# A change to a kernel

A Trainium2 kernel in raw Bass. Each change is traced through the code before it is run; then its result is given, and at the end why.

## The inputs

From the reference program:

~~~python
kernel_name = 'mk_adaln_d1_jaxref_r8_2eb056'
~~~

The reference program's inputs, by name, type and shape:

~~~text
L0_attn_x: float32 [2, 1024, 128]
L0_attn_W_dq: float32 [128, 32]
L0_attn_W_uq: float32 [32, 128]
L0_attn_W_dkv: float32 [128, 32]
L0_attn_W_uk: float32 [32, 128]
L0_attn_W_uv: float32 [32, 128]
L0_attn_W_o: float32 [128, 128]
L0_ffn_Wr1: float32 [128, 32]
L0_ffn_br1: float32 [32]
L0_ffn_Wr2: float32 [32, 8]
L0_ffn_br2: float32 [8]
L0_ffn_Ws1: float32 [128, 512]
L0_ffn_bs1: float32 [512]
L0_ffn_Ws2: float32 [512, 128]
L0_ffn_bs2: float32 [128]
L0_ffn_We1: float32 [8, 128, 512]
L0_ffn_be1: float32 [8, 512]
L0_ffn_We2: float32 [8, 512, 128]
L0_ffn_be2: float32 [8, 128]
L0_c: float32 [2, 128]
L0_wmod: float32 [128, 768]
~~~

## The kernel

This version passes the check below. Parts that the changes do not touch are left out, as marked.

~~~python
from contextlib import ExitStack
import concourse.bass as bass
from concourse import mybir
ALU = mybir.AluOpType
ACT = mybir.ActivationFunctionType
AX_X = mybir.AxisListType.X
F32 = mybir.dt.float32
BF16 = mybir.dt.bfloat16
U32 = mybir.dt.uint32
P = 128
LOWEST = -3.0e38
EPS = 1e-5
SLOTS = [0, 7, 1, 6, 2, 5, 3, 4]
HQ = 4
DK = 8
VW = 32
NEG_ROW = 96
CROSS = 72
def score_units():
    out = []
    for j in SLOTS:
        w = 1024 - P * j
        n = 1 if w > 512 else (2 if w > 256 else 4)
        pitch = 1024 // n if w > 256 or n == 1 else w
        out.append([(j, h, n, w, pitch) for h in range(0, HQ, n)])
    return out
def max_units():
    out = []
    for i in range(8):
        w = P * (i + 1)
        if w > 512:
            out += [(i, 0, 512, False, 0), (i, 512, w - 512, True, 1)]
        else:
            out.append((i, 0, w, True, 0))
    return out
def adaln_layer(nc, x, cT, wmod, wdqT, wdkvT, wuq, wuk, wuv, wo, wr1, br1, wr2, br2,
                ws1, ws2, bs2, we1, we2, be2, b1T, out):
    B, S, C = x.shape
    assert (B, S, C) == (2, 1024, 128)
    NT = B * S // P
    NE = we1.shape[0]
    FF = ws1.shape[1]
    NF = FF // P
    NQ = 16 // HQ
    T = B * NQ
    UNITS = score_units()
    NU = sum(len(u) for u in UNITS)
    UBASE = [sum(len(u) for u in UNITS[:s]) for s in range(9)]
    MAXU = [(h, *m) for h in range(HQ) for m in max_units()]
    NM = len(MAXU)
    AUX0 = NM + 1
    AUXN = NM + 3
    NLOAD = 12
    STEPS = 4
    with ExitStack() as ctx:
        def sb(name, shape, dt):
            return ctx.enter_context(nc.sbuf_tensor(name, shape, dt))
        def sem(name):
            return ctx.enter_context(nc.semaphore(name))
        sc = ctx.enter_context(nc.psum_tensor("sc", [P, 4, 512], F32))
        aux = ctx.enter_context(nc.psum_tensor("aux", [P, 2, 512], F32))
        oacc = ctx.enter_context(nc.psum_tensor("oacc", [P, 2, 512], F32))
# ... lines 63 to 75 left out
        ident = sb("ident", [P, P], F32)
        identb = sb("identb", [P, P], BF16)
        after = sb("after", [P, P], BF16)
        slab = sb("slab", [P, 512], F32)
# ... lines 80 to 84 left out
        gabs = sb("gabs", [P, 2, B, C], F32)
        gsgn = sb("gsgn", [P, 2, B, C], F32)
# ... lines 87 to 95 left out
        r1 = sb("r1", [P, 2, 512], F32)
        valt = sb("valt", [P, NT, C], F32)
        S1 = sb("S1", [P, 2, 2, HQ * S], BF16)
        S2 = sb("S2", [P, 2, 2, HQ * S], BF16)
        vb = sb("vb", [P, 2, 8, HQ, VW], F32)
        pr = sb("pr", [P, 2, HQ, S], F32)
        mxp = sb("mxp", [P, 2, HQ * 8, 2], F32)
        negm = sb("negm", [P, HQ * 8], F32)
        negr = sb("negr", [P, HQ * 8], F32)
        neg3 = sb("neg3", [P, 3, HQ * 8], BF16)
        negT = sb("negT", [96, P], BF16)
        osb = sb("osb", [P, 2, 512], F32)
        rden = sb("rden", [P, 2, 4, HQ], F32)
# ... lines 109 to 133 left out
        kd = nc.dram_tensor("k_parts", [T, HQ, 3, DK, S], BF16, kind="Internal").ap()
        qd = nc.dram_tensor("q_parts", [T, HQ, 3, DK, S], BF16, kind="Internal").ap()
        names = """x_in0 x_in1 w_in w2_in parts_out0 parts_out1 s1_in0 s1_in1 s2_in0 s2_in1 negrow y_out ew0 ew1
# ... lines 137 to 139 left out
            vb_ready pv_done o_done at_ready at_done pj_ready x2_done var2_ready std2_ready
# ... lines 141 to 146 left out
        s1_in = [s["s1_in0"], s["s1_in1"]]
        s2_in = [s["s2_in0"], s["s2_in1"]]
        ew = [s["ew0"], s["ew1"]]
        block = ctx.enter_context(nc.Block())
        QK = [(b, kq, half) for b in range(B) for kq in range(2) for half in range(2)]
        qk_bank = [sc[:, 2, :], sc[:, 3, :], oacc[:, 1, :]]
        @block.sync
        def _(sp):
# ... lines 155 to 162 left out
            def store_parts(b):
                for kq, dst in ((0, kd), (1, qd)):
                    for part in range(3):
                        done = 4 * b + 2 * kq + 2
                        sp.wait_ge((s["hi_ready"], s["mid_ready"], s["lo_ready"])[part], done)
                        sp.dma_start(
                            dst[NQ * b:NQ * b + NQ, :, part, :, :].rearrange("t h d n -> (t h) d n"),
                            parts[:, kq, part, b * S:(b + 1) * S]).then_inc(parts_out[b], 16)
            def load_s1(u, p):
                sp.wait_ge(parts_out[p], 96)
                sp.sem_inc(s["passed_s"], 1)
                kt = kd[bass.ds(NQ * p + u, 1)].rearrange("t h a d n -> (t h) a d n")
                qt = qd[bass.ds(NQ * p + u, 1)].rearrange("t h a d n -> (t h) a d n")
                for a in range(3):
                    sp.dma_start(S1[24 * a:24 * a + 24, p, 0, :].rearrange("r (h n) -> r h n", h=HQ),
                                 kt.rearrange("h b d n -> (b d) h n")).then_inc(s1_in[p], 16)
                    for b in range(3):
                        r = 24 * a + 8 * b
                        sp.dma_start(S1[r:r + 8, p, 1, :].rearrange("r (h n) -> r h n", h=HQ),
                                     qt[:, a, :, :].rearrange("h d n -> d h n")).then_inc(s1_in[p], 16)
            def copy_s2(p):
                for kq in range(2):
                    sp.dma_start(S2[0:CROSS, p, kq, :], S1[0:CROSS, p, kq, :]).then_inc(s2_in[p], 16)
            def neg_rows(p):
                sp.dma_start(S2[NEG_ROW:NEG_ROW + 3, p, 1, :].rearrange("r (s q) -> r s q", q=P),
                             negT[:, :]).then_inc(s["negrow"], 16)
            store_parts(0)
            load_s1(0, 0)
            sp.wait_ge(s1_in[0], 16 * NLOAD)
            sp.wait_ge(s["pad_ready"], 1)
            copy_s2(0)
            store_parts(1)
            load_s1(0, 1)
            sp.wait_ge(s["aux_free"], AUX0)
            neg_rows(0)
            def body(t, u, p, load, more):
                if load:
                    sp.wait_ge(s["aux_ready"], AUX0 + AUXN * t - 1)
                    sp.wait_ge(s2_in[p], 32 * u + 32)
                    load_s1(u + 1, p)
                if more:
                    sp.wait_ge(s1_in[1 - p], 16 * NLOAD * (u + p + 1))
                    sp.sem_inc(s["passed_s"], 1)
                    sp.wait_ge(s["score_ready"], NU * t + UBASE[1])
                    copy_s2(1 - p)
                    sp.wait_ge(s["aux_free"], AUX0 + AUXN * t + NM + 1)
                    neg_rows(1 - p)
            with sp.Fori(0, T // 2 - 1) as u:
                for p in range(2):
                    body(2 * u + p, u, p, True, True)
            body(T - 2, T // 2 - 1, 0, False, True)
            sp.wait_ge(s["score_ready"], NU * T)
            with sp.Fori(0, NE // 2) as u:
                for p in range(2):
                    e = 2 * u + p
                    sp.wait_ge(s["dn_ready"], STEPS * e + 1)
                    sp.sem_inc(s["passed_s"], 1)
# ... lines 220 to 231 left out
            def chained(ins):
                link[0] += 1
                ins.then_inc(s["chain_p"], 1)
                pool.wait_ge(s["chain_p"], link[0])
# ... lines 236 to 263 left out
            def split_max(v):
                pool.sem_inc(s["passed_p"], 1)
                pool.tensor_copy(neg3[:, 0, :], negm[:, :]).then_inc(s["chain_p"], 1)
                pool.wait_ge(s["chain_p"], v + 1)
                pool.tensor_tensor(negr[:, :], negm[:, :], neg3[:, 0, :], ALU.subtract).then_inc(s["chain_p"], 1)
                pool.wait_ge(s["chain_p"], v + 2)
                pool.sem_inc(s["passed_p"], 1)
                pool.tensor_copy(neg3[:, 1, :], negr[:, :]).then_inc(s["chain_p"], 1)
                pool.wait_ge(s["chain_p"], v + 3)
                pool.tensor_tensor(neg3[:, 2, :], negr[:, :], neg3[:, 1, :], ALU.subtract).then_inc(s["neg3_ready"], 1)
            def values(u, p):
                pool.wait_ge(s["v_done"], 4)
                src = valt[:, 8 * p:8 * p + 8, bass.ds(HQ * DK * u, HQ * DK)]
                pool.tensor_copy(vb[:, p, :, :, 0:DK],
                                 src.rearrange("p j (h d) -> p j h d", h=HQ)).then_inc(s["vb_ready"], 1)
# ... lines 279 to 282 left out
            def body(t, u, p):
                pool.wait_ge(s["pv_done"], 8 * t + 1)
                values(u + p, 1 - p)
                pool.wait_ge(s["negm_ready"], t + 2)
                split_max(base + 3 * t + 3)
# ... lines 288 to 301 left out
        def _(act):
            act.sem_inc(s["o_done"], 1)
# ... lines 304 to 308 left out
            def root(b):
                act.wait_ge(s["var_ready"], b + 1)
                act.activation(std[:, 8 * b:8 * b + 8], var[:, 8 * b:8 * b + 8], ACT.Sqrt).then_inc(s["std_ready"], 1)
            def h_out(g):
                act.wait_ge(s["xT_ready"], g + 1)
                if g == 0:
                    act.wait_ge(s["mod_done"], 1)
                act.activation(hT[:, 512 * g:512 * g + 512], sc[:, g % 2, :], ACT.Identity,
                               bias=modT[:, 0, g // 2:g // 2 + 1],
                               scale=scl[:, 0, g // 2:g // 2 + 1]).then_inc(s["hT_ready"], 1)
            def hi(n):
                b, kq, half = QK[n]
                act.wait_ge(s["qk_ready"], n + 1)
                act.activation(parts[:, kq, 0, b * S + 512 * half:b * S + 512 * half + 512], qk_bank[n % 3],
                               ACT.Copy).then_inc(s["hi_ready"], 1)
            def mid(n):
                b, kq, half = QK[n]
                act.wait_ge(s["r1_ready"], n + 1)
                act.activation(parts[:, kq, 1, b * S + 512 * half:b * S + 512 * half + 512], r1[:, n % 2, :],
                               ACT.Copy).then_inc(s["mid_ready"], 1)
            def v_out(g):
                act.wait_ge(s["v_ready"], g + 1)
                act.activation(
                    valt[:, 4 * g:4 * g + 4, :], aux[:, g % 2, :].rearrange("p (n c) -> p n c", n=4),
                    ACT.Copy).then_inc(s["v_done"], 1)
# ... lines 334 to 344 left out
            def exps(t, slot):
                for n, (j, h, nh, w, pitch) in enumerate(UNITS[slot]):
                    g = NU * t + UBASE[slot] + n
                    act.wait_ge(s["score_ready"], g + 1)
                    if n == 0:
                        if not isinstance(t, int) or 8 * t + slot > 1:
                            act.wait_ge(s["pv_done"], 8 * t + slot)
                    buf = (UBASE[slot] + n) % 2
                    src = sc[:, 2 * buf:2 * buf + 2, :].rearrange("p a c -> p (a c)")
                    src = src[:, 0:nh * pitch].rearrange("p (h c) -> p h c", h=nh)[:, :, 0:w]
                    act.activation(pr[:, slot % 2, h:h + nh, P * j:P * j + w], src, ACT.Exp,
                                   scale=float(DK) ** -0.5).then_inc(s["exp_done"], 1)
            def o_out(t, c, aux_before):
                act.wait_ge(s["pv_done"], 8 * t + 8 + c)
                if c == 0:
                    act.wait_ge(s["aux_ready"], aux_before)
                act.activation(osb[:, c, :], oacc[:, c, :], ACT.Copy).then_inc(s["o_done"], 1)
            exps(0, 0)
            def body(t, more):
                for slot in range(1, 8):
                    exps(t, slot)
                o_out(t, 0, AUX0 + AUXN * t)
                o_out(t, 1, None)
                if more:
                    exps(t + 1, 0)
            with act.Fori(0, T // 2 - 1) as u:
                for p in range(2):
                    body(2 * u + p, True)
            body(T - 2, True)
            body(T - 1, False)
            for g in range(4):
                act.wait_ge(s["at_ready"], g + 1)
                if g >= 2:
                    act.wait_ge(s["pj_ready"], g - 1)
                act.activation(aT[:, g % 2, :], sc[:, g, :], ACT.Copy).then_inc(s["at_done"], 1)
            act.wait_ge(s["var2_ready"], 1)
            act.activation(std[:, :], var[:, :], ACT.Sqrt).then_inc(s["std2_ready"], 1)
            for g in range(4):
                act.wait_ge(s["x2T_ready"], g + 1)
                act.activation(h2T[:, 512 * g:512 * g + 512], sc[:, g, :], ACT.Identity,
                               bias=modT[:, 3, g // 2:g // 2 + 1],
                               scale=scl[:, 1, g // 2:g // 2 + 1]).then_inc(s["h2T_ready"], 1)
                act.wait_ge(s["rt_ready"], g + 1)
                act.activation(r1T[0:32, 512 * g:512 * g + 512], aux[0:32, g % 2, :], ACT.Relu,
# ... lines 389 to 393 left out
            def silu(k, c, bias):
                for f in range(NF):
                    act.wait_ge(s["up_ready"], NF * k + f + 1)
                    if f == 0 and (not isinstance(k, int) or k >= 2):
                        act.wait_ge(s["dn_ready"], k - 1)
                    act.activation(sT[:, c % 2, f, 0:512], sc[:, f, :], ACT.Silu,
                                   bias=bias[:, f:f + 1]).then_inc(s["silu_done"], 1)
# ... lines 401 to 410 left out
        def _(dve):
            link = [0]
            def chained(ins):
                link[0] += 1
                ins.then_inc(s["chain_v"], 1)
                dve.wait_ge(s["chain_v"], link[0])
            def tile_stats(n):
                dve.bn_stats(stats[:, n, :], x_sb[:, n, :])
            def rstd(ns, wait):
                dve.wait_ge(*wait)
                chained(dve.reciprocal(rst[:, ns], std[:, ns]))
                chained(dve.tensor_tensor(nwt[:, ns], rst[:, ns], rst[:, ns], ALU.mult))
                chained(dve.tensor_tensor(nwt[:, ns], nwt[:, ns], var[:, ns], ALU.mult))
                chained(dve.tensor_scalar(nwt[:, ns], nwt[:, ns], -0.5, 1.5, ALU.mult, ALU.add))
                chained(dve.tensor_tensor(rst[:, ns], rst[:, ns], nwt[:, ns], ALU.mult))
            def aggregate(ns, done):
                ins = None
                for n in ns:
                    ins = dve.bn_stats(stats[:, n, :], x_sb[:, n, :])
                chained(ins)
                for n in ns:
                    ins = dve.bn_aggr(mv[:, n, :], stats[:, n, :])
                chained(ins)
                dve.tensor_scalar(var[:, ns[0]:ns[-1] + 1], mv[:, ns[0]:ns[-1] + 1, 1], EPS, None,
                                  ALU.add).then_inc(done, 1)
            def normalise(n, done):
                dve.tensor_scalar(xn[:, n, :], x_sb[:, n, :], mv[:, n, 0:1], rst[:, n:n + 1], ALU.subtract,
                                  ALU.mult).then_inc(done, 1)
# ... lines 439 to 463 left out
            def residue(n):
                b, kq, half = QK[n]
                dve.wait_ge(s["hi_ready"], n + 1)
                if n >= 2:
                    dve.wait_ge(s["lo_ready"], n - 1)
                dve.tensor_tensor(r1[:, n % 2, :], qk_bank[n % 3],
                                  parts[:, kq, 0, b * S + 512 * half:b * S + 512 * half + 512],
                                  ALU.subtract).then_inc(s["r1_ready"], 1)
# ... lines 472 to 480 left out
            def partial_maxima(a0, p):
                for k, (h, i, k0, w, diagonal, place) in enumerate(MAXU):
                    bank = aux[:, (a0[1] + k) % 2, 0:w]
                    at = mxp[:, p, 8 * h + i, place:place + 1]
                    dve.wait_ge(s["aux_ready"], a0[0] + k + 1)
                    if diagonal:
                        dve.sem_inc(s["passed_v"], 1)
                        ins = dve.tensor_tensor_reduce(bank, bank, slab[:, 512 - w:512], 1.0, LOWEST,
                                                       ALU.add, ALU.max, at)
                    else:
                        ins = dve.tensor_reduce(at, bank, AX_X, ALU.max)
                    ins.then_inc(s["aux_free"], 1)
                dve.wait_ge(s["aux_free"], a0[0] + NM)
            def maxima(p):
                dve.tensor_reduce(negm[:, :], mxp[:, p, :, :], AX_X, ALU.max, negate=True).then_inc(s["negm_ready"], 1)
            def neg_out(a, par):
                dve.wait_ge(s["aux_ready"], a + 1)
                dve.tensor_copy(negT[:, :], aux[0:96, par, 0:64].bitcast(BF16)).then_inc(s["aux_free"], 1)
            def attn_out(u, p, c, a, par, v):
                dve.wait_ge(s["aux_ready"], a + 1)
                ps = aux[:, par, :].rearrange("p (i h c) -> p i h c", i=4, h=HQ)
                dve.reciprocal(rden[:, c, :, :], ps[:, :, :, DK]).then_inc(s["chain_v"], 1)
                dve.wait_ge(s["chain_v"], v + 1)
                dst = attn[:, 8 * p + 4 * c:8 * p + 4 * c + 4, bass.ds(HQ * DK * u, HQ * DK)]
                dve.tensor_tensor(dst.rearrange("p i (h c) -> p i h c", h=HQ), ps[:, :, :, 0:DK],
                                  rden[:, c, :, :].unsqueeze(3).broadcast_to([P, 4, HQ, DK]),
                                  ALU.mult).then_inc(s["aux_free"], 1)
            dve.wait_ge(s["const_ready"], 5)
            partial_maxima((0, 0), 0)
            maxima(0)
            neg_out(NM, NM % 2)
            base = link[0]
            def body(t, u, p, more):
                a0 = AUX0 + AUXN * t
                par = (AUX0 + AUXN * p) % 2
                if more:
                    partial_maxima((a0, par), 1 - p)
                    dve.wait_ge(s["neg3_ready"], t + 1)
                    maxima(1 - p)
                    dve.wait_ge(s["negrow"], 16 * t + 16)
                    neg_out(a0 + NM, (par + NM) % 2)
                n = NM + 1 if more else 0
                for c in range(2):
                    attn_out(u, p, c, a0 + n + c, (par + n + c) % 2, base + 2 * t + c)
            with dve.Fori(0, T // 2 - 1) as u:
                for p in range(2):
                    body(2 * u + p, u, p, True)
            body(T - 2, T // 2 - 1, 0, True)
            body(T - 1, T // 2 - 1, 1, False)
            link[0] = base + 2 * T
            for g in range(4):
                dve.wait_ge(s["pj_ready"], g + 1)
                ins = dve.tensor_tensor(x_sb[:, 4 * g:4 * g + 4, :], oacc[:, g % 2, :].rearrange("p (n c) -> p n c", n=4),
                                        x_sb[:, 4 * g:4 * g + 4, :], ALU.add)
                ins.then_inc(s["x2_done"], 1)
            dve.wait_ge(s["x2_done"], 4)
            aggregate(list(range(NT)), s["var2_ready"])
            rstd(slice(0, NT), (s["std2_ready"], 1))
# ... lines 539 to 571 left out
            def down_bank(c):
                return oacc[:, c % 2, :].rearrange("p (n c) -> p n c", n=4)
# ... lines 574 to 603 left out
        def _(pe):
            pe.sem_inc(s["pv_done"], 1)
            pe.wait_ge(s["w_in"], 128)
# ... lines 607 to 620 left out
            def x_turn(g):
                if g >= 2:
                    pe.wait_ge(s["hT_ready"], g - 1)
                for i in range(4):
                    n = 4 * g + i
                    pe.wait_ge(s["xn_ready"], n + 1)
                    ins = pe.transpose(sc[:, g % 2, P * i:P * i + P], xn[:, n, :], ident[:, :])
                ins.then_inc(s["xT_ready"], 1)
            def project(n):
                b, kq, half = QK[n]
                pe.wait_ge(s["hT_ready"], 2 * b + half + 1)
                if n >= 3:
                    pe.wait_ge(s["r1_ready"], n - 2)
                pe.matmul(qk_bank[n % 3], wqkv[:, 1 - kq, :], hT[:, b * S + 512 * half:b * S + 512 * half + 512],
                          start=True, stop=True).then_inc(s["qk_ready"], 1)
            def project_v(g):
                if g >= 2:
                    pe.wait_ge(s["v_done"], g - 1)
                elif g == 1:
                    pe.wait_ge(s["mod_done"], 1)
                for i in range(4):
                    n = 4 * g + i
                    ins = pe.matmul(aux[:, g % 2, P * i:P * i + P], hT[:, P * n:P * n + P], wqkv[:, 2, :],
                                    start=True, stop=True)
                ins.then_inc(s["v_ready"], 1)
# ... lines 646 to 658 left out
            def max_scores(a0, par, p, units):
                for k in units:
                    h, i, k0, w, diagonal, place = MAXU[k]
                    a = a0 + k
                    if not isinstance(a, int) or a >= 2:
                        pe.wait_ge(s["aux_free"], a - 1)
                    ins = pe.matmul(aux[:, (par + k) % 2, 0:w], S1[0:CROSS, p, 1, S * h + P * i:S * h + P * i + P],
                                    S1[0:CROSS, p, 0, S * h + k0:S * h + k0 + w], start=True, stop=True)
                    ins.then_inc(s["aux_ready"], 1)
            def turn_max(a, par, n):
                pe.wait_ge(s["neg3_ready"], n)
                pe.wait_ge(s["aux_free"], a - 1)
                pe.transpose(aux[0:96, par, 0:64].bitcast(BF16), neg3[:, :, :].rearrange("p a c -> p (a c)"),
                             identb[:, :]).then_inc(s["aux_ready"], 1)
            def scores(t, slot, p):
                for n, (j, h0, nh, w, pitch) in enumerate(UNITS[slot]):
                    g = NU * t + UBASE[slot] + n
                    if not isinstance(g, int) or g >= 2:
                        pe.wait_ge(s["exp_done"], g - 1)
                    if slot == 0 and n == 0:
                        pe.wait_ge(s["negrow"], 16 * t + 16)
                    buf = (UBASE[slot] + n) % 2
                    dst = sc[:, 2 * buf:2 * buf + 2, :].rearrange("p a c -> p (a c)")
                    for k in range(nh):
                        h = h0 + k
                        for c in range(0, w, 512):
                            m = min(512, w - c)
                            q = S * h + P * j + c
                            pe.matmul(dst[:, pitch * k + c:pitch * k + c + m],
                                            S2[0:NEG_ROW + 3, p, 0, S * h + P * j:S * h + P * j + P],
                                            S2[0:NEG_ROW + 3, p, 1, q:q + m], start=True, stop=True)
                        ins = pe.matmul(dst[:, pitch * k:pitch * k + P], identb[:, :], after[:, :],
                                        start=False, stop=True, skip_group_check=True)
                    ins.then_inc(s["score_ready"], 1)
            def weigh(t, slot, p):
                j = SLOTS[slot]
                pe.wait_ge(s["exp_done"], NU * t + UBASE[slot + 1])
                if slot == 0:
                    pe.wait_ge(s["vb_ready"], t + 1)
                    pe.wait_ge(s["o_done"], 2 * t + 1)
                for c in range(2):
                    q0 = max(512 * c, P * j)
                    if q0 >= 512 * c + 512:
                        continue
                    for h in range(HQ):
                        ins = pe.matmul(oacc[VW * h:VW * h + VW, c, q0 - 512 * c:512], vb[:, p, j, h, :],
                                        pr[:, slot % 2, h, q0:512 * c + 512],
                                        start=(slot == 0), stop=(slot == (6 if c == 0 else 7)))
                ins.then_inc(s["pv_done"], 1)
            def turn_out(t, c, a, par):
                pe.wait_ge(s["o_done"], 2 * t + c + 2)
                pe.wait_ge(s["aux_free"], a - 1)
                for i in range(4):
                    ins = pe.transpose(aux[:, par, P * i:P * i + P], osb[:, c, P * i:P * i + P], ident[:, :])
                ins.then_inc(s["aux_ready"], 1)
            def body(t, u, p, more):
                a0 = AUX0 + AUXN * t
                par = (AUX0 + AUXN * p) % 2
                per = NM // 6
                for slot in range(1, 8):
                    scores(t, slot, p)
                    if slot == 7:
                        pass
                    if more and slot == 1:
                        pe.wait_ge(s1_in[1 - p], 16 * NLOAD * (u + p + 1))
                    if more and slot < 7:
                        max_scores(a0, par, 1 - p, range(per * (slot - 1), per * slot))
                    weigh(t, slot - 1, p)
                if more:
                    turn_max(a0 + NM, (par + NM) % 2, t + 2)
                weigh(t, 7, p)
                n = NM + 1 if more else 0
                for c in range(2):
                    turn_out(t, c, a0 + n + c, (par + n + c) % 2)
            def next_scores(t, u, p):
                pe.wait_ge(s2_in[1 - p], 32 * (u + p + 1))
                scores(t + 1, 0, 1 - p)
            pe.wait_ge(s["v_done"], 4)
            pe.wait_ge(s1_in[0], 16 * NLOAD)
            max_scores(0, 0, 0, range(NM))
            turn_max(NM, NM % 2, 1)
            pe.wait_ge(s2_in[0], 32)
            pe.wait_ge(s["r1_ready"], 8)
            scores(0, 0, 0)
            with pe.Fori(0, T // 2 - 1) as u:
                for p in range(2):
                    body(2 * u + p, u, p, True)
                    next_scores(2 * u + p, u, p)
            body(T - 2, T // 2 - 1, 0, True)
            next_scores(T - 2, T // 2 - 1, 0)
            body(T - 1, T // 2 - 1, 1, False)
            pe.wait_ge(s["exp_done"], NU * T)
            pe.wait_ge(s["aux_free"], AUX0 + AUXN * (T - 1) + 2)
            pe.wait_ge(s["wog_ready"], 1)
            for g in range(5):
                if g < 4:
                    for i in range(4):
                        n = 4 * g + i
                        ins = pe.transpose(sc[:, g, P * i:P * i + P], attn[:, n, :],
                                           ident[:, :])
                    ins.then_inc(s["at_ready"], 1)
                if g:
                    k = g - 1
                    pe.wait_ge(s["at_done"], k + 1)
                    if k >= 2:
                        pe.wait_ge(s["x2_done"], k - 1)
# ... lines 765 to 790 left out
            def up(k, c, w):
                for f in range(NF):
                    if not isinstance(k, int) or k >= 1:
                        pe.wait_ge(s["silu_done"], NF * k + f - NF + 1)
                    pe.matmul(sc[:, f, :], w[:, P * f:P * f + P], h2T[:, 512 * c:512 * c + 512],
                              start=True, stop=True).then_inc(s["up_ready"], 1)
# ... lines 797 to 822 left out
            def first_up(k, p):
                up(k, 0, wup[:, p, :])
# ... lines 825 to 828 left out
            def rest(k0, p):
                for c in range(1, STEPS):
                    up(k0 + c, c, wup[:, p, :])
                    down(k0 + c - 1, c - 1, wdn[:, p, :, :], False)
            def finish(k0, p, count):
                pe.wait_ge(ew[1 - p], count)
                first_up(k0 + STEPS, 1 - p)
                down(k0 + 3, 3, wdn[:, p, :, :], False)
# ... lines 837 to 846 left out
def kernel(**inputs):
# ... lines 848 to 853 left out
    NE, F = a["ffn_be1"].shape
# ... lines 855 to 864 left out
    for name, v in data.items():
        v = _np.ascontiguousarray(v)
        arrays[f"in_{name}"] = v
        args.append(nc.dram_tensor(f"in_{name}", v.shape, _mybir.dt.from_np(v.dtype), kind="ExternalInput").ap())
    out = nc.dram_tensor("out_y", a["attn_x"].shape, _mybir.dt.float32, kind="ExternalOutput").ap()
# ... lines 870 to 873 left out
~~~

## The check

Each version is built for the chip and then run in the instruction-level simulator with its race detector on. The run must end, and the outputs must be finite and agree with the reference within bounds. A version can fail by a data race, a semaphore race, a deadlock, NaN or inf, wrong values, a read of memory that it has not written, or a refusal by the build. The simulator fills memory that was never written with NaN and refuses most reads of bytes that still belong to an earlier tile. The race detector takes semaphore waits and drains, with what follows from them, as order. Queue order serves between TensorE's matmuls and transposes, except in the row-tile case below; on another engine it does not order a compute instruction's write after an earlier compute instruction's read, whatever the distance. It also counts as data races, when nothing orders them, two engines on one PSUM bank and 32-partition quadrant, reads included; two matmuls from different row tiles of one tiling mode into one bank and quadrant; and two Pool instructions in which different Q7 cores both read or both write the same 16 partitions, the cores being counted from each operand's start partition. A wait on an engine's compute instruction covers its earlier compute instructions. Most reads of SBUF or PSUM bytes last written under another tensor's name are refused, padding included.

## Change 1, to the kernel above

~~~diff
--- before.py
+++ after.py
@@ -33,6 +33,27 @@
         else:
             out.append((i, 0, w, True, 0))
     return out
+def pair_steps(q):
+    units = score_units()
+    return [(slot, n) for slot in (2 * q, 2 * q + 1) for n in range(len(units[slot]))]
+TURN = (1, 2, 3, 0)
+def aux_plan(nm, more, ahead):
+    plan = {}
+    for q in TURN:
+        steps = len(pair_steps(q))
+        units = []
+        if q in (1, 2) and more:
+            units = [("max", 1, nm // 2 + (q - 1) * nm // 4 + k) for k in range(nm // 4)]
+        if q in (3, 0) and ahead:
+            units = [("max", 2, (0 if q == 3 else nm // 4) + k) for k in range(nm // 4)]
+        n = len(units)
+        plan[q] = [units[n * i // steps:n * (i + 1) // steps] for i in range(steps)]
+    if more:
+        plan[3][TURN_STEP].append(("turn", 0, 0))
+        plan[0][3].append(("out", 0, 0))
+        plan[0][4].append(("out", 1, 0))
+    return plan
+TURN_STEP = 3
 def adaln_layer(nc, x, cT, wmod, wdqT, wdkvT, wuq, wuk, wuv, wo, wr1, br1, wr2, br2,
                 ws1, ws2, bs2, we1, we2, be2, b1T, out):
     B, S, C = x.shape
@@ -48,8 +69,12 @@
     UBASE = [sum(len(u) for u in UNITS[:s]) for s in range(9)]
     MAXU = [(h, *m) for h in range(HQ) for m in max_units()]
     NM = len(MAXU)
-    AUX0 = NM + 1
+    AUX0 = NM + NM // 2 + 1
     AUXN = NM + 3
+    FULL = aux_plan(NM, True, True)
+    NOT_AHEAD = aux_plan(NM, True, False)
+    TURNED = NM // 2 + sum(len(x) for x in FULL[3][:TURN_STEP]) + len(FULL[3][TURN_STEP]) - 1
+    FIRST = 4
     NLOAD = 12
     STEPS = 4
     with ExitStack() as ctx:
@@ -82,8 +107,6 @@
         modT = sb("modT", [P, 6, B], F32)
         scl = sb("scl", [P, 2, B], F32)
         gB = sb("gB", [P, 2, B, C], F32)
-        gabs = sb("gabs", [P, 2, B, C], F32)
-        gsgn = sb("gsgn", [P, 2, B, C], F32)
         wog = sb("wog", [P, B, C], F32)
         stats = sb("stats", [P, NT, 6], F32)
         mv = sb("mv", [P, NT, 2], F32)
@@ -93,18 +116,20 @@
         nwt = sb("nwt", [P, NT], F32)
         hT = sb("hT", [P, NT * P], F32)
         parts = sb("parts", [P, 2, 3, NT * P], BF16)
-        r1 = sb("r1", [P, 2, 512], F32)
         valt = sb("valt", [P, NT, C], F32)
         S1 = sb("S1", [P, 2, 2, HQ * S], BF16)
         S2 = sb("S2", [P, 2, 2, HQ * S], BF16)
         vb = sb("vb", [P, 2, 8, HQ, VW], F32)
         pr = sb("pr", [P, 2, HQ, S], F32)
+        prs = sb("prs", [P, HQ, 512], F32)
         mxp = sb("mxp", [P, 2, HQ * 8, 2], F32)
         negm = sb("negm", [P, HQ * 8], F32)
         negr = sb("negr", [P, HQ * 8], F32)
+        gsgn, gabs = (pr[:, 0, k, 0:2 * B * C].rearrange("p (k b c) -> p k b c", k=2, b=B) for k in range(2))
         neg3 = sb("neg3", [P, 3, HQ * 8], BF16)
         negT = sb("negT", [96, P], BF16)
         osb = sb("osb", [P, 2, 512], F32)
+        r1 = osb
         rden = sb("rden", [P, 2, 4, HQ], F32)
         attn = sb("attn", [P, NT, C], F32)
         xn = attn
@@ -137,7 +162,7 @@
             const_ready pad_ready chain_v chain_p chain_a cs_ready csb_ready comp_ready wqkv_ready mod_ready mod_done
             var_ready std_ready xn_ready xT_ready hT_ready qk_ready hi_ready r1_ready mid_ready lo_ready
             v_ready v_done aux_ready aux_free negm_ready neg3_ready score_ready exp_done
-            vb_ready pv_done o_done at_ready at_done pj_ready x2_done var2_ready std2_ready
+            vb_ready pv_done o_done out_turned at_ready at_done pj_ready x2_done var2_ready std2_ready
             xn2_ready x2T_ready h2T_ready rt_ready r1T_ready lg_ready ge_ready gx_ready gp_ready wgt_ready wt_ready
             wT_ready up_ready silu_done dn_ready acc_done cur_ready y_ready wog_ready
             passed_v passed_s passed_p""".split()
@@ -193,24 +218,26 @@
             copy_s2(0)
             store_parts(1)
             load_s1(0, 1)
-            sp.wait_ge(s["aux_free"], AUX0)
+            sp.wait_ge(s["aux_free"], NM + FIRST + 1)
             neg_rows(0)
-            def body(t, u, p, load, more):
+            sp.wait_ge(s2_in[0], 32)
+            load_s1(1, 0)
+            def body(t, u, p, load, whole=True):
+                sp.wait_ge(s1_in[1 - p], 16 * NLOAD * (u + p + 1))
+                sp.sem_inc(s["passed_s"], 1)
+                sp.wait_ge(s["score_ready"], NU * t + UBASE[2])
+                copy_s2(1 - p)
+                sp.wait_ge(s["aux_free"], AUX0 + AUXN * t + (TURNED if whole else NM // 2) + 1)
+                neg_rows(1 - p)
                 if load:
-                    sp.wait_ge(s["aux_ready"], AUX0 + AUXN * t - 1)
-                    sp.wait_ge(s2_in[p], 32 * u + 32)
-                    load_s1(u + 1, p)
-                if more:
-                    sp.wait_ge(s1_in[1 - p], 16 * NLOAD * (u + p + 1))
-                    sp.sem_inc(s["passed_s"], 1)
-                    sp.wait_ge(s["score_ready"], NU * t + UBASE[1])
-                    copy_s2(1 - p)
-                    sp.wait_ge(s["aux_free"], AUX0 + AUXN * t + NM + 1)
-                    neg_rows(1 - p)
-            with sp.Fori(0, T // 2 - 1) as u:
+                    sp.wait_ge(s2_in[1 - p], 32 * (u + p + 1))
+                    load_s1(u + 1 + p, 1 - p)
+            with sp.Fori(0, T // 2 - 2) as u:
                 for p in range(2):
-                    body(2 * u + p, u, p, True, True)
-            body(T - 2, T // 2 - 1, 0, False, True)
+                    body(2 * u + p, u, p, True)
+            body(T - 4, T // 2 - 2, 0, True)
+            body(T - 3, T // 2 - 2, 1, False)
+            body(T - 2, T // 2 - 1, 0, False, whole=False)
             sp.wait_ge(s["score_ready"], NU * T)
             with sp.Fori(0, NE // 2) as u:
                 for p in range(2):
@@ -342,36 +369,45 @@
                 mid(4 * b + 3)
                 v_out(2 * b)
                 v_out(2 * b + 1)
-            def exps(t, slot):
-                for n, (j, h, nh, w, pitch) in enumerate(UNITS[slot]):
+            def exps(t, q, steps):
+                for slot, n in steps:
+                    j, h, nh, w, pitch = UNITS[slot][n]
                     g = NU * t + UBASE[slot] + n
+                    if n == 0:
+                        used = 8 * t + (2 * q + 1 if slot % 2 else 2 * q - 2)
+                        if not isinstance(t, int) or used > 1:
+                            act.wait_ge(s["pv_done"], used)
                     act.wait_ge(s["score_ready"], g + 1)
-                    if n == 0:
-                        if not isinstance(t, int) or 8 * t + slot > 1:
-                            act.wait_ge(s["pv_done"], 8 * t + slot)
                     buf = (UBASE[slot] + n) % 2
                     src = sc[:, 2 * buf:2 * buf + 2, :].rearrange("p a c -> p (a c)")
                     src = src[:, 0:nh * pitch].rearrange("p (h c) -> p h c", h=nh)[:, :, 0:w]
-                    act.activation(pr[:, slot % 2, h:h + nh, P * j:P * j + w], src, ACT.Exp,
-                                   scale=float(DK) ** -0.5).then_inc(s["exp_done"], 1)
-            def o_out(t, c, aux_before):
+                    if slot % 2:
+                        dst = prs[:, h:h + nh, P * j - 512:P * j - 512 + w]
+                    else:
+                        dst = pr[:, q % 2, h:h + nh, P * j:P * j + w]
+                    act.activation(dst, src, ACT.Exp, scale=float(DK) ** -0.5).then_inc(s["exp_done"], 1)
+            def o_out(t, c):
                 act.wait_ge(s["pv_done"], 8 * t + 8 + c)
-                if c == 0:
-                    act.wait_ge(s["aux_ready"], aux_before)
+                if not isinstance(t, int) or t >= 1:
+                    act.wait_ge(s["out_turned"], 2 * t + 1 + c)
                 act.activation(osb[:, c, :], oacc[:, c, :], ACT.Copy).then_inc(s["o_done"], 1)
-            exps(0, 0)
-            def body(t, more):
-                for slot in range(1, 8):
-                    exps(t, slot)
-                o_out(t, 0, AUX0 + AUXN * t)
-                o_out(t, 1, None)
-                if more:
-                    exps(t + 1, 0)
+            exps(0, 0, pair_steps(0))
+            def body(t, last=False):
+                for q in (1, 2, 3):
+                    exps(t, q, pair_steps(q))
+                if not last:
+                    exps(t + 1, 0, pair_steps(0)[0:2])
+                o_out(t, 0)
+                if not last:
+                    exps(t + 1, 0, pair_steps(0)[2:3])
+                o_out(t, 1)
+                if not last:
+                    exps(t + 1, 0, pair_steps(0)[3:])
             with act.Fori(0, T // 2 - 1) as u:
                 for p in range(2):
-                    body(2 * u + p, True)
-            body(T - 2, True)
-            body(T - 1, False)
+                    body(2 * u + p)
+            body(T - 2)
+            body(T - 1, last=True)
             for g in range(4):
                 act.wait_ge(s["at_ready"], g + 1)
                 if g >= 2:
@@ -478,27 +514,28 @@
                 normalise(n, s["xn_ready"])
             for n in range(4, 8):
                 residue(n)
-            def partial_maxima(a0, p):
-                for k, (h, i, k0, w, diagonal, place) in enumerate(MAXU):
-                    bank = aux[:, (a0[1] + k) % 2, 0:w]
-                    at = mxp[:, p, 8 * h + i, place:place + 1]
-                    dve.wait_ge(s["aux_ready"], a0[0] + k + 1)
-                    if diagonal:
-                        dve.sem_inc(s["passed_v"], 1)
-                        ins = dve.tensor_tensor_reduce(bank, bank, slab[:, 512 - w:512], 1.0, LOWEST,
-                                                       ALU.add, ALU.max, at)
-                    else:
-                        ins = dve.tensor_reduce(at, bank, AX_X, ALU.max)
-                    ins.then_inc(s["aux_free"], 1)
-                dve.wait_ge(s["aux_free"], a0[0] + NM)
-            def maxima(p):
+            def bank(a):
+                return aux[:, a % 2, :]
+            def max_unit(k, a, par, p):
+                h, i, k0, w, diagonal, place = MAXU[k]
+                src = bank(par)[:, 0:w]
+                at = mxp[:, p, 8 * h + i, place:place + 1]
+                dve.wait_ge(s["aux_ready"], a + 1)
+                if diagonal:
+                    dve.sem_inc(s["passed_v"], 1)
+                    ins = dve.tensor_tensor_reduce(src, src, slab[:, 512 - w:512], 1.0, LOWEST, ALU.add, ALU.max, at)
+                else:
+                    ins = dve.tensor_reduce(at, src, AX_X, ALU.max)
+                ins.then_inc(s["aux_free"], 1)
+            def maxima(p, a):
+                dve.wait_ge(s["aux_free"], a)
                 dve.tensor_reduce(negm[:, :], mxp[:, p, :, :], AX_X, ALU.max, negate=True).then_inc(s["negm_ready"], 1)
             def neg_out(a, par):
                 dve.wait_ge(s["aux_ready"], a + 1)
-                dve.tensor_copy(negT[:, :], aux[0:96, par, 0:64].bitcast(BF16)).then_inc(s["aux_free"], 1)
+                dve.tensor_copy(negT[:, :], bank(par)[0:96, 0:64].bitcast(BF16)).then_inc(s["aux_free"], 1)
             def attn_out(u, p, c, a, par, v):
                 dve.wait_ge(s["aux_ready"], a + 1)
-                ps = aux[:, par, :].rearrange("p (i h c) -> p i h c", i=4, h=HQ)
+                ps = bank(par).rearrange("p (i h c) -> p i h c", i=4, h=HQ)
                 dve.reciprocal(rden[:, c, :, :], ps[:, :, :, DK]).then_inc(s["chain_v"], 1)
                 dve.wait_ge(s["chain_v"], v + 1)
                 dst = attn[:, 8 * p + 4 * c:8 * p + 4 * c + 4, bass.ds(HQ * DK * u, HQ * DK)]
@@ -506,27 +543,39 @@
                                   rden[:, c, :, :].unsqueeze(3).broadcast_to([P, 4, HQ, DK]),
                                   ALU.mult).then_inc(s["aux_free"], 1)
             dve.wait_ge(s["const_ready"], 5)
-            partial_maxima((0, 0), 0)
-            maxima(0)
-            neg_out(NM, NM % 2)
+            for k in range(NM):
+                max_unit(k, k, k, 0)
+            maxima(0, NM)
+            for k in range(FIRST):
+                max_unit(k, NM + k, NM + k, 1)
+            neg_out(NM + FIRST, NM + FIRST)
+            for k in range(FIRST, NM // 2):
+                max_unit(k, NM + 1 + k, NM + 1 + k, 1)
             base = link[0]
-            def body(t, u, p, more):
+            def body(t, u, p, plan):
+                a = 0
                 a0 = AUX0 + AUXN * t
-                par = (AUX0 + AUXN * p) % 2
-                if more:
-                    partial_maxima((a0, par), 1 - p)
-                    dve.wait_ge(s["neg3_ready"], t + 1)
-                    maxima(1 - p)
-                    dve.wait_ge(s["negrow"], 16 * t + 16)
-                    neg_out(a0 + NM, (par + NM) % 2)
-                n = NM + 1 if more else 0
-                for c in range(2):
-                    attn_out(u, p, c, a0 + n + c, (par + n + c) % 2, base + 2 * t + c)
+                par = AUX0 + AUXN * p
+                for q in TURN:
+                    for kind, k, unit in [x for step in plan[q] for x in step]:
+                        if kind == "max":
+                            max_unit(unit, a0 + a, par + a, (p + k) % 2)
+                        elif kind == "turn":
+                            dve.wait_ge(s["negrow"], 16 * t + 16)
+                            neg_out(a0 + a, par + a)
+                        else:
+                            attn_out(u, p, k, a0 + a, par + a, base + 2 * t + k)
+                        a += 1
+                    if q == 2:
+                        dve.wait_ge(s["neg3_ready"], t + 1)
+                        maxima(1 - p, a0 + a)
+                return a
             with dve.Fori(0, T // 2 - 1) as u:
                 for p in range(2):
-                    body(2 * u + p, u, p, True)
-            body(T - 2, T // 2 - 1, 0, True)
-            body(T - 1, T // 2 - 1, 1, False)
+                    body(2 * u + p, u, p, FULL)
+            a = AUX0 + AUXN * (T - 2) + body(T - 2, T // 2 - 1, 0, NOT_AHEAD)
+            for c in range(2):
+                attn_out(T // 2 - 1, 1, c, a + c, a + c, base + 2 * (T - 1) + c)
             link[0] = base + 2 * T
             for g in range(4):
                 dve.wait_ge(s["pj_ready"], g + 1)
@@ -603,6 +652,7 @@
         @block.tensor
         def _(pe):
             pe.sem_inc(s["pv_done"], 1)
+            pe.sem_inc(s["out_turned"], 2)
             pe.wait_ge(s["w_in"], 128)
             for k in range(3):
                 ins = pe.matmul(aux[:, 0, P * k:P * k + P], wd_sb[:, min(k, 1), :], wu_sb[:, k, :],
@@ -656,99 +706,116 @@
                 project(n)
             project_v(2)
             project_v(3)
-            def max_scores(a0, par, p, units):
-                for k in units:
-                    h, i, k0, w, diagonal, place = MAXU[k]
-                    a = a0 + k
-                    if not isinstance(a, int) or a >= 2:
-                        pe.wait_ge(s["aux_free"], a - 1)
-                    ins = pe.matmul(aux[:, (par + k) % 2, 0:w], S1[0:CROSS, p, 1, S * h + P * i:S * h + P * i + P],
-                                    S1[0:CROSS, p, 0, S * h + k0:S * h + k0 + w], start=True, stop=True)
-                    ins.then_inc(s["aux_ready"], 1)
+            def max_scores(k, a, par, p):
+                h, i, k0, w, diagonal, place = MAXU[k]
+                if not isinstance(a, int) or a >= 2:
+                    pe.wait_ge(s["aux_free"], a - 1)
+                pe.matmul(aux[:, par % 2, 0:w], S1[0:CROSS, p, 1, S * h + P * i:S * h + P * i + P],
+                          S1[0:CROSS, p, 0, S * h + k0:S * h + k0 + w], start=True, stop=True).then_inc(s["aux_ready"], 1)
             def turn_max(a, par, n):
                 pe.wait_ge(s["neg3_ready"], n)
                 pe.wait_ge(s["aux_free"], a - 1)
-                pe.transpose(aux[0:96, par, 0:64].bitcast(BF16), neg3[:, :, :].rearrange("p a c -> p (a c)"),
+                pe.transpose(aux[0:96, par % 2, 0:64].bitcast(BF16), neg3[:, :, :].rearrange("p a c -> p (a c)"),
                              identb[:, :]).then_inc(s["aux_ready"], 1)
-            def scores(t, slot, p):
-                for n, (j, h0, nh, w, pitch) in enumerate(UNITS[slot]):
-                    g = NU * t + UBASE[slot] + n
-                    if not isinstance(g, int) or g >= 2:
-                        pe.wait_ge(s["exp_done"], g - 1)
-                    if slot == 0 and n == 0:
-                        pe.wait_ge(s["negrow"], 16 * t + 16)
-                    buf = (UBASE[slot] + n) % 2
-                    dst = sc[:, 2 * buf:2 * buf + 2, :].rearrange("p a c -> p (a c)")
-                    for k in range(nh):
-                        h = h0 + k
-                        for c in range(0, w, 512):
-                            m = min(512, w - c)
-                            q = S * h + P * j + c
-                            pe.matmul(dst[:, pitch * k + c:pitch * k + c + m],
-                                            S2[0:NEG_ROW + 3, p, 0, S * h + P * j:S * h + P * j + P],
-                                            S2[0:NEG_ROW + 3, p, 1, q:q + m], start=True, stop=True)
-                        ins = pe.matmul(dst[:, pitch * k:pitch * k + P], identb[:, :], after[:, :],
-                                        start=False, stop=True, skip_group_check=True)
-                    ins.then_inc(s["score_ready"], 1)
-            def weigh(t, slot, p):
+            def score_unit(t, slot, n, p):
+                j, h0, nh, w, pitch = UNITS[slot][n]
+                g = NU * t + UBASE[slot] + n
+                if not isinstance(g, int) or g >= 2:
+                    pe.wait_ge(s["exp_done"], g - 1)
+                if slot == 0 and n == 0:
+                    pe.wait_ge(s["negrow"], 16 * t + 16)
+                buf = (UBASE[slot] + n) % 2
+                dst = sc[:, 2 * buf:2 * buf + 2, :].rearrange("p a c -> p (a c)")
+                for k in range(nh):
+                    h = h0 + k
+                    for c in range(0, w, 512):
+                        m = min(512, w - c)
+                        q = S * h + P * j + c
+                        pe.matmul(dst[:, pitch * k + c:pitch * k + c + m],
+                                  S2[0:NEG_ROW + 3, p, 0, S * h + P * j:S * h + P * j + P],
+                                  S2[0:NEG_ROW + 3, p, 1, q:q + m], start=True, stop=True)
+                    ins = pe.matmul(dst[:, pitch * k:pitch * k + P], identb[:, :], after[:, :],
+                                    start=False, stop=True, skip_group_check=True)
+                ins.then_inc(s["score_ready"], 1)
+            def weigh(t, slot, c, p):
                 j = SLOTS[slot]
-                pe.wait_ge(s["exp_done"], NU * t + UBASE[slot + 1])
-                if slot == 0:
+                q0 = max(512 * c, P * j)
+                if c == 0 or slot % 2:
+                    pe.wait_ge(s["exp_done"], NU * t + UBASE[slot + 1])
+                if slot == 0 and c == 0:
                     pe.wait_ge(s["vb_ready"], t + 1)
                     pe.wait_ge(s["o_done"], 2 * t + 1)
-                for c in range(2):
-                    q0 = max(512 * c, P * j)
-                    if q0 >= 512 * c + 512:
-                        continue
-                    for h in range(HQ):
-                        ins = pe.matmul(oacc[VW * h:VW * h + VW, c, q0 - 512 * c:512], vb[:, p, j, h, :],
-                                        pr[:, slot % 2, h, q0:512 * c + 512],
-                                        start=(slot == 0), stop=(slot == (6 if c == 0 else 7)))
-                ins.then_inc(s["pv_done"], 1)
+                for h in range(HQ):
+                    if slot % 2:
+                        src = prs[:, h, q0 - 512:512]
+                    else:
+                        src = pr[:, slot // 2 % 2, h, q0:512 * c + 512]
+                    ins = pe.matmul(oacc[VW * h:VW * h + VW, c, q0 - 512 * c:512], vb[:, p, j, h, :], src,
+                                    start=(slot == 0), stop=(slot == (6 if c == 0 else 7)))
+                if c == 1:
+                    ins.then_inc(s["pv_done"], 1)
             def turn_out(t, c, a, par):
                 pe.wait_ge(s["o_done"], 2 * t + c + 2)
                 pe.wait_ge(s["aux_free"], a - 1)
                 for i in range(4):
-                    ins = pe.transpose(aux[:, par, P * i:P * i + P], osb[:, c, P * i:P * i + P], ident[:, :])
+                    ins = pe.transpose(aux[:, par % 2, P * i:P * i + P], osb[:, c, P * i:P * i + P], ident[:, :])
                 ins.then_inc(s["aux_ready"], 1)
-            def body(t, u, p, more):
+                pe.sem_inc(s["out_turned"], 1)
+            def weigh_pair(t, q, p, step):
+                if step < 2:
+                    weigh(t, 2 * q, step, p)
+                if step == 1:
+                    weigh(t, 2 * q + 1, 1, p)
+            def body(t, u, p, plan, more):
+                a = 0
                 a0 = AUX0 + AUXN * t
-                par = (AUX0 + AUXN * p) % 2
-                per = NM // 6
-                for slot in range(1, 8):
-                    scores(t, slot, p)
-                    if slot == 7:
-                        pass
-                    if more and slot == 1:
-                        pe.wait_ge(s1_in[1 - p], 16 * NLOAD * (u + p + 1))
-                    if more and slot < 7:
-                        max_scores(a0, par, 1 - p, range(per * (slot - 1), per * slot))
-                    weigh(t, slot - 1, p)
-                if more:
-                    turn_max(a0 + NM, (par + NM) % 2, t + 2)
-                weigh(t, 7, p)
-                n = NM + 1 if more else 0
-                for c in range(2):
-                    turn_out(t, c, a0 + n + c, (par + n + c) % 2)
-            def next_scores(t, u, p):
-                pe.wait_ge(s2_in[1 - p], 32 * (u + p + 1))
-                scores(t + 1, 0, 1 - p)
+                par = AUX0 + AUXN * p
+                for q in TURN if more else (1, 2, 3):
+                    at = (t + 1, 1 - p) if q == 0 else (t, p)
+                    if q == 0:
+                        pe.wait_ge(s2_in[1 - p], 32 * (u + p + 1))
+                    if q == 3 and plan is FULL:
+                        pe.wait_ge(s1_in[p], 16 * NLOAD * (u + 2))
+                    for step, (slot, n) in enumerate(pair_steps(q)):
+                        score_unit(at[0], slot, n, at[1])
+                        weigh_pair(t, (q - 1) % 4, p, step)
+                        for kind, k, unit in plan[q][step] if plan else ():
+                            if kind == "max":
+                                max_scores(unit, a0 + a, par + a, (p + k) % 2)
+                            elif kind == "turn":
+                                turn_max(a0 + a, par + a, t + 2)
+                            else:
+                                turn_out(t, k, a0 + a, par + a)
+                            a += 1
+                return a
             pe.wait_ge(s["v_done"], 4)
             pe.wait_ge(s1_in[0], 16 * NLOAD)
-            max_scores(0, 0, 0, range(NM))
-            turn_max(NM, NM % 2, 1)
+            for k in range(NM):
+                max_scores(k, k, k, 0)
+            pe.wait_ge(s1_in[1], 16 * NLOAD)
+            for k in range(FIRST):
+                max_scores(k, NM + k, NM + k, 1)
+            turn_max(NM + FIRST, NM + FIRST, 1)
+            for k in range(FIRST, NM // 4):
+                max_scores(k, NM + 1 + k, NM + 1 + k, 1)
             pe.wait_ge(s2_in[0], 32)
             pe.wait_ge(s["r1_ready"], 8)
-            scores(0, 0, 0)
+            steps = len(pair_steps(0))
+            for step, (slot, n) in enumerate(pair_steps(0)):
+                score_unit(0, slot, n, 0)
+                for k in range(NM // 4 + NM // 4 * step // steps, NM // 4 + NM // 4 * (step + 1) // steps):
+                    max_scores(k, NM + 1 + k, NM + 1 + k, 1)
             with pe.Fori(0, T // 2 - 1) as u:
                 for p in range(2):
-                    body(2 * u + p, u, p, True)
-                    next_scores(2 * u + p, u, p)
-            body(T - 2, T // 2 - 1, 0, True)
-            next_scores(T - 2, T // 2 - 1, 0)
-            body(T - 1, T // 2 - 1, 1, False)
+                    body(2 * u + p, u, p, FULL, True)
+            a = AUX0 + AUXN * (T - 2) + body(T - 2, T // 2 - 1, 0, NOT_AHEAD, True)
+            body(T - 1, T // 2 - 1, 1, None, False)
+            for step in range(2):
+                weigh_pair(T - 1, 3, 1, step)
+            for c in range(2):
+                turn_out(T - 1, c, a + c, a + c)
             pe.wait_ge(s["exp_done"], NU * T)
-            pe.wait_ge(s["aux_free"], AUX0 + AUXN * (T - 1) + 2)
+            pe.wait_ge(s["aux_free"], a + 2)
             pe.wait_ge(s["wog_ready"], 1)
             for g in range(5):
                 if g < 4:
~~~

### Trace

1. Hunks in order.
- `pair_steps`, `TURN`, `aux_plan`: a static schedule of aux units.
- `AUX0`, `FULL`, `NOT_AHEAD`, `TURNED`, `FIRST`: constants for `aux_ready`/`aux_free`.
- `gabs`, `gsgn` become views of `pr`; `r1` becomes `osb`; `prs` is new; semaphore `out_turned` is new.
- SP: `load_s1` moves to run two tokens ahead; new counts on `aux_free`, `score_ready`, `s2_in`.
- ACT: `exps` by slot pairs, odd slots into `prs`; `o_out` waits on `out_turned` and interleaves with the next token's exps.
- DVE: `max_unit`, and a body driven by the plan.
- PE: `sem_inc(out_turned, 2)`, `score_unit`, `weigh` per half, a body driven by the plan, a new tail.

2. Constants. Slot widths are 1024, 128, 896, 256, 768, 384, 640, 512. Units per slot are 4,1,4,1,4,2,4,2, so NU=22 and UBASE=[0,4,5,9,10,14,16,20,22]. Pairs have 5, 5, 6, 6 steps. `max_units` has 12 entries, so NM=48, AUX0=73, AUXN=51, T=8. FULL holds 12+12+(12+1)+(12+2)=51 entries, equal to AUXN. The turn index is 24+6+2=32, which is TURNED. In NOT_AHEAD it is 24=NM//2. The prologue uses 48+4+1+20=73 entries, equal to AUX0.

3. Space. Removed: `gabs` and `gsgn` at 2048 bytes each, and `r1` at 4096. Added: `prs` at 4×512×4=8192. The net per partition is 0.

4. Aliases: can the early data still be live when `pr` or `osb` is overwritten? The views keep the names `pr` and `osb`. The first exp waits on `score_ready`, whose matmul followed `negrow` 16, from SP after `aux_free` 53 on DVE. `neg3_ready` 1 from Pool is also behind it, so earlier DVE and Pool reads are ordered. `osb` is written later still; `r1` ends with the parts stored before `s1_in`. The uses of `gabs`/`gsgn` are left out, so nothing is claimed about a later use.

5. SP and S1. The prologue's `load_s1(1, 0)` follows `aux_free` 53 (all 48 units that read S1[0] are consumed) and `s2_in[0]` 32 (the copy has read it). Body t loads token t+3 into S1[1-p], after the turn of t has been freed. Token t+1's units ended at index 23 of t, so its readers are done.
Trips: t=0 loads token 3; t=3 loads token 6; t=4 (u=2, p=0) loads u=3, token 7; t=5 and t=6 load nothing. PE at q=3 waits `16 * NLOAD * (u + 2)` on S1[p]: at t=0 that is 384, met by the prologue load; at t=5 (u=2) it is 768, the fourth load, token 7. The next load into a half always comes after PE consumed the present one, so no later increment can satisfy a wait.

6. S2 and negT. `copy_s2(1-p)` waits `score_ready` 22t+5, past every score of token t-1, the last reader of that half. `neg_rows` waits `aux_free` 73+51t+33, the completion of index 32; at t=6 `whole=False` gives +25, index 24. The DVE rewrite of `negT` waits `negrow` 16t+16, and PE waits 16(t+1)+16 before token t+1, the (t+2)th row write. The counts agree.

7. DVE and `mxp`. Body t at q=3 writes `mxp[p]` for token t+2. It was last read by `maxima` in body t-1. Does anything besides queue order separate them? `dve.wait_ge(s["neg3_ready"], t + 1)` stands before q=3, and Pool produced that value only after that reduction. For t=0 it is `neg3_ready` 1 after `maxima(0, NM)`. The same wait protects `negm`. The reduction's input is covered by `aux_free` a0+24, since units 0 to 23 were earlier indices. For t=7, `rden` is rewritten with no `maxima` between; `aux_ready` 407 follows PE's wait for `aux_free` 405, which includes index 404, the `attn_out` of (6,0); c=1 works likewise through 406.

8. `pr` and `prs`. `pv_done` starts at 1 and gains one per slot on c=1; even slots run c=0 and 1, odd only c=1, so 8 per token. Even slot 2q needs slot 2q-4 finished: value 8t+2q-2, as coded; for q=0 that is slot 4 of t-1. Odd slot 2q+1 needs slot 2q-1: 8t+2q+1, as coded. For t=0, values -2, 1, 0 are rightly skipped. Reads `prs[:, h, q0 - 512:512]` and `pr[..., q0:512 * c + 512]` lie inside what exp wrote, so no stale column is read.

9. `osb`. `pe.sem_inc(s["out_turned"], 1)` is a sequencer increment; the Trainium skill's PSUM page says a trailing sequencer increment is no completion signal. Can ACT then overwrite `osb` under the transposes? `o_out(t, c)` also waits `pv_done` 8t+8+c, carried by weigh matmuls of body t or the tail, issued after `turn_out` of t-1. TensorE matmuls complete in program order, and the wait covers earlier instructions. That wait alone supplies the order. Its counts are live: 2 initially, 2t+2 after token t-1, and at t=7 the need is 15 and 16 against 16. The `sem_inc` by 2 is a plain amount argument.

10. Deadlock at q=0 of body t. Step 0 needs exp 22t+21 and `negrow`; the turn was queued at q=3. Step 1 needs exp 22t+22; slot 7's exp needs `pv_done` 8t+7, given by pair 2 at q=3 step 1. Steps 2 and 3 need the exps of units 0 and 1, which ACT runs before `o_out`. `turn_out` 0 needs `o_out(t,0)`, which needs `pv_done` 8t+8 from step 1. Step 4 needs unit 2's exp, placed after `o_out` 0 and ready since step 2. `turn_out` 1 then needs `o_out(t,1)`, whose 8t+9 also came at step 1. Finally unit 3 and slot 1 are consumed. In q=1, slot 3's exp wants 8t+3, given at step 1; in q=2, slot 5 wants 8t+5, likewise. Pool's 8t+1 is reached in body t-1, so the turn's `neg3_ready` t+2 is reachable. No cycle appears.

11. PSUM. `sc` buffers alternate and PE waits `exp_done` g-1. `aux` bank reuse waits `aux_free` a-1 on both sides' parities; DVE and PE walk the plan identically. `o_out(t,0)` reads bank 0 of `oacc` after slot 6, while slot 7 writes only bank 1. `weigh` slot 0 waits `o_done` 2t+1, and starts all 512 columns of each quadrant before accumulating.

12. Tail. Body 6 returns 12+12+1+2=27, so a=73+306+27=406 on both engines with equal parity. Body 7 has `plan` None and scores only pairs 1 to 3. The two last turns and the `aux_free` 408 wait match DVE's two `attn_out` calls.

13. Weighing. No fault follows from the printed lines. The riskiest access is the `osb` rewrite beside the sequencer increment, closed by `act.wait_ge(s["pv_done"], 8 * t + 8 + c)`. Residual risk lies in the unseen uses of `gabs` and `gsgn`. The forecast is a pass.

Verdict before the run: it passes the check (chance of passing: 79 in 100).

### Result

The version passed the check.

## Why change 1 passed

A near version deadlocked:

~~~text
DeadlockException: Deadlock detected!
simulate(): machine quiescent with 9 timeline(s) still parked — deadlock:
  Core 0: DVE waits for PE, PE waits for DVE.
  The program has branches, so an instruction said to be still to come may never run.
  Core 0: DVE is stuck at I-1557 (TensorReduce, kernel.py:528): aux_ready (Sem137) is 71 and must be >= 72. PE I-2807 (Matmult, kernel.py:712) would add 1, but PE is stuck at it; 130 more instructions would add to it.
  Core 0: PE is stuck at I-2807 (Matmult, kernel.py:712): aux_free (Sem138) is 71 and must be >= 72. DVE I-1557 (TensorReduce, kernel.py:528) would add 1, but DVE is stuck at it; 132 more instructions would add to it.
[cut]
~~~

From that version to this one:

~~~diff
--- before.py
+++ after.py
@@ -390,5 +390,5 @@
                 act.wait_ge(s["pv_done"], 8 * t + 8 + c)
                 if not isinstance(t, int) or t >= 1:
-                    act.wait_ge(s["out_turned"], 2 * t - 1 + c)
+                    act.wait_ge(s["out_turned"], 2 * t + 1 + c)
                 act.activation(osb[:, c, :], oacc[:, c, :], ACT.Copy).then_inc(s["o_done"], 1)
             exps(0, 0, pair_steps(0))
@@ -653,4 +653,5 @@
         def _(pe):
             pe.sem_inc(s["pv_done"], 1)
+            pe.sem_inc(s["out_turned"], 2)
             pe.wait_ge(s["w_in"], 128)
             for k in range(3):
@@ -800,8 +801,8 @@
             pe.wait_ge(s2_in[0], 32)
             pe.wait_ge(s["r1_ready"], 8)
-            per = NM // 4 // len(pair_steps(0))
+            steps = len(pair_steps(0))
             for step, (slot, n) in enumerate(pair_steps(0)):
                 score_unit(0, slot, n, 0)
-                for k in range(NM // 4 + per * step, NM // 4 + per * step + per):
+                for k in range(NM // 4 + NM // 4 * step // steps, NM // 4 + NM // 4 * (step + 1) // steps):
                     max_scores(k, NM + 1 + k, NM + 1 + k, 1)
             with pe.Fori(0, T // 2 - 1) as u:
~~~

The fragile place is the PE prologue, whose entries must equal `AUX0 = NM + NM // 2 + 1` = 73, the count DVE consumes and body 0 starts from. PE issues 48 units, `FIRST` = 4, one turn, `range(FIRST, NM // 4)` = 8, then 12 spread over five score steps. The line `range(NM // 4 + NM // 4 * step // steps, NM // 4 + NM // 4 * (step + 1) // steps)` gives 2, 2, 3, 2, 3 = 12, with units 12 to 23.

The near version had `per = NM // 4 // len(pair_steps(0))` = 12 // 5 = 2, so ten units, 12 to 21, and 71 entries. DVE's `range(FIRST, NM // 2)` still asked for unit 22 at index 49 + 22 = 71: `aux_ready` is 71 and must be 72. Unit 22 is off-diagonal, which fits the TensorReduce. PE had gone on, most likely to the first unit of body 0 with a = 73, and `pe.wait_ge(s["aux_free"], a - 1)` wants 72 against 71. Each held the other's increment.

The deciding rule comes from the code: both engines must issue and consume the same aux sequence, since each wait names an absolute count. The message confirms both counts. Behaviour on a chip is not run.

The trace in hindsight. The forecast was right. Two statements are false, neither with an effect on the outcome. Step 1 says `load_s1` runs two tokens ahead, but `load_s1(u + 1 + p, 1 - p)` in body t loads token t+3, as step 5 says; the old code loaded t+2. Step 8 says the value 0 at t=0 is skipped, but slot 2 of token 0 is run inside `act.Fori`, where t is not an int, so the wait for 0 is issued and is met at once; only -2 and 1 are skipped. Step 2 decided it with "48+4+1+20=73", but it never split PE's 20 into 8 and the per-step 2, 2, 3, 2, 3, so the floor division that broke the near version went untested. Step 11's "DVE and PE walk the plan identically" concerns the plan-driven bodies; the prologue does not use the plan. Step 12 carried the same sequence correctly to 406 and 408.

Step 4 rested on left-out lines for the uses of `gabs` and `gsgn` and said so. Steps 4 and 7 also lean on Pool's first `split_max` call, which is not printed. The pass settles both doubts for the simulator.

To carry over. When work paired between two engines by absolute semaphore counts is spread over loop steps, sum each engine's integer ranges separately: 12 // 5 taken five times drops two units, while cumulative bounds keep all twelve.
